# A change to a kernel

A Trainium2 kernel in Tile for eight cores. Each change is traced through the code before it is run; then its result is given, and at the end why.

## The inputs

From the reference program:

~~~python
kernel_name = 'mk_decoder_preln_d1_seqx_r4_e17f54'
~~~

The reference program's inputs, by name, type and shape, before any split over the cores:

~~~text
x: bfloat16 [4, 512, 512]
ctx_2048: bfloat16 [4, 512, 512]
L0_attn_wq: bfloat16 [512, 2048]
L0_attn_wk: bfloat16 [512, 512]
L0_attn_wv: bfloat16 [512, 512]
L0_attn_wo: bfloat16 [2048, 512]
L0_ffn_Wg: bfloat16 [512, 8]
L0_ffn_W1: bfloat16 [8, 512, 704]
L0_ffn_W3: bfloat16 [8, 512, 704]
L0_ffn_W2: bfloat16 [8, 704, 512]
L0_ffn_sw1: bfloat16 [512, 704]
L0_ffn_sw3: bfloat16 [512, 704]
L0_ffn_sw2: bfloat16 [704, 512]
~~~

## The kernel

This version passes the check below.

~~~python
import numpy as np
import ml_dtypes
import concourse.bass as bass
from concourse import mybir
from concourse.masks import make_identity
from concourse.replica_groups import get_cc_xor_peer_info
from concourse.libnrt import logical_to_physical_core_id, get_dma_mask_from_physical, CoreAddress
F32 = mybir.dt.float32
BF = mybir.dt.bfloat16
I32 = mybir.dt.int32
U32 = mybir.dt.uint32
AF = mybir.ActivationFunctionType
ALU = mybir.AluOpType
AX = mybir.AxisListType
POOL = mybir.EngineType.Pool
SPLIT = 2.0 ** 20
SUBN = 1.5 * 2.0 ** 14
GRP = [list(range(8))]
PAIR = [[0, 1], [2, 3], [4, 5], [6, 7]]
MT = [128, 128, 128, 128, 96, 96]
MO = [0, 128, 256, 384, 512, 608]
def input_shard_spec():
    b = ("core_a", "core_b")
    a = ("core_a", "core_b", "hbm")
    return {
        "x": (b, None, None),
        "ctx_2048": (b, None, None),
        "L0_attn_wq": (None, "hbm"),
        "L0_attn_wk": (None, "hbm"),
        "L0_attn_wv": (None, "hbm"),
        "L0_attn_wo": ("hbm", None),
        "L0_ffn_W1": (a, None, None),
        "L0_ffn_W3": (a, None, None),
        "L0_ffn_W2": (a, None, None),
    }
def _rope_table():
    pos = np.arange(512, dtype=np.float32)
    fr = (10000.0 ** (-np.arange(0, 64, 2, dtype=np.float32) / 64)).astype(np.float32)
    th = np.outer(fr, pos).astype(np.float32)
    cs = np.stack([np.cos(th), np.sin(th)], 1)
    return np.tile(cs, (4, 1, 1)).astype(ml_dtypes.bfloat16)
class _InOrder:
    def __init__(self, tc, eng):
        self.tc, self.eng, self.on = tc, eng, False
    def __getattr__(self, name):
        fn = getattr(self.eng, name)
        def call(*a, **k):
            ins = fn(*a, **k)
            return self.tc.keep_in_program_order(ins) if self.on else ins
        return call
def kernel(tc, ins, outs):
    nc = tc.nc
    G, SP = nc.gpsimd, nc.sync
    T, S, V = _InOrder(tc, nc.tensor), _InOrder(tc, nc.scalar), _InOrder(tc, nc.vector)
    pin = tc.keep_in_program_order
    pid = nc.partition_id(engines=[mybir.EngineType.DVE])
    par = pid % 2
    with (
        tc.sbuf_pool(name="cst", bufs=1) as cst,
        tc.sbuf_pool(name="big", bufs=1) as big,
        tc.sbuf_pool(name="wrk", bufs=2) as wrk,
        tc.sbuf_pool(name="sml", bufs=4) as sml,
        tc.psum_pool(name="psA", bufs=2) as psA,
        tc.psum_pool(name="psB", bufs=2) as psB,
        tc.psum_pool(name="psC", bufs=2) as psC,
        tc.tile_pool(name="drm", bufs=1, space=bass.MemoryType.DRAM) as drm,
    ):
        xt = big.tile([128, 4, 512], BF, name="xt")
        xsrc = ins["x"][0].rearrange("(n p) d -> p n d", p=128)
        for t in range(4):
            SP.dma_start(out=xt[:, t], in_=xsrc[:, t])
        wk = big.tile([128, 4, 256], BF, name="wk")
        SP.dma_start(out=wk[:], in_=ins["L0_attn_wk"].rearrange("(n p) d -> p n d", p=128))
        cs = cst.tile([128, 2, 512], BF, name="cs")
        SP.dma_start(out=cs[:], in_=nc.inline_tensor(_rope_table(), name="ropetab")[:])
        wq = big.tile([128, 4, 1024], BF, name="wq", tag="wqsel")
        wqs = ins["L0_attn_wq"].rearrange("(n p) d -> p n d", p=128)
        for t in range(4):
            SP.dma_start(out=wq[:, t], in_=wqs[:, t])
        wv = big.tile([128, 4, 256], BF, name="wv")
        SP.dma_start(out=wv[:], in_=ins["L0_attn_wv"].rearrange("(n p) d -> p n d", p=128))
        cx = big.tile([128, 4, 512], BF, name="cx")
        SP.dma_start(out=cx[:], in_=ins["ctx_2048"][0].rearrange("(n p) d -> p n d", p=128))
        wo = big.tile([128, 8, 512], BF, name="wo")
        SP.dma_start(out=wo[:], in_=ins["L0_attn_wo"].rearrange("(n p) d -> p n d", p=128))
        wg = cst.tile([128, 4, 16], BF, name="wg")
        SP.dma_start(out=wg[:, :, 0:8], in_=ins["L0_ffn_Wg"].rearrange("(n p) d -> p n d", p=128))
        def load_ffn(nm, a1, a3, a2):
            w1 = big.tile([128, 4, 704], BF, name=nm + "1")
            pin(SP.dma_start(out=w1[:], in_=a1.rearrange("(n p) d -> p n d", p=128)))
            w3 = big.tile([128, 4, 704], BF, name=nm + "3")
            pin(SP.dma_start(out=w3[:], in_=a3.rearrange("(n p) d -> p n d", p=128)))
            w2 = big.tile([128, 6, 512], BF, name=nm + "2")
            pin(SP.dma_start(out=w2[:, 0:4], in_=a2[0:512].rearrange("(n p) d -> p n d", p=128)))
            pin(SP.dma_start(out=w2[0:96, 4:6], in_=a2[512:704].rearrange("(n p) d -> p n d", p=96)))
            return w1, w3, w2
        ones = cst.tile([128, 512], BF, name="ones")
        V.memset(ones[:], 1.0)
        wrm = psC.tile([128, 512], F32, name="mm")
        for _ in range(17):
            T.matmul(wrm[:], lhsT=ones[:, 0:128], rhs=ones[:], start=True, stop=True)
        ident = cst.tile([128, 128], BF, name="ident")
        make_identity(nc, ident[:])
        vx = big.tile([128, 4, 4, 65], BF, name="vx")
        def rsqrt(y, var, n, eps=1e-5):
            vh = sml.tile([128, n], F32, name="vh%d" % n)
            V.tensor_scalar(vh[:], var, eps, 0.5, ALU.add, ALU.mult)
            V.tensor_scalar(y.bitcast(I32), vh[:].bitcast(I32), -0.5, float(0x5F3759DF - (1 << 22)), ALU.mult, ALU.add)
            for _ in range(2):
                t = sml.tile([128, n], F32, name="nt%d" % n)
                if n == 1:
                    V.scalar_tensor_tensor(t[:], y, vh[:], y, ALU.mult, ALU.mult)
                else:
                    V.tensor_tensor(t[:], y, y, ALU.mult)
                    V.tensor_tensor(t[:], t[:], vh[:], ALU.mult)
                V.scalar_tensor_tensor(y, t[:], 1.5, y, ALU.subtract, ALU.mult)
            return vh
        def ln_stats(src):
            st = sml.tile([128, 6], F32, name="st")
            V.bn_stats(st[:], src)
            mv = sml.tile([128, 2], F32, name="mv")
            V.bn_aggr(mv[:], st[:])
            return mv
        def transpose4(src, dst, both=True, pool=0):
            ps_, nm_ = ((psC, "mm"), (psB, "pv"), (psA, "big"))[pool]
            tp = ps_.tile([128, 4, 128], BF, name=nm_)
            for k in range(4):
                T.transpose(tp[:, k], src[:, k * 128:(k + 1) * 128], ident[:])
            if both == "act":
                S.copy(dst, tp[:])
            elif both:
                S.copy(dst[:, 0:2], tp[:, 0:2])
                V.tensor_copy(dst[:, 2:4], tp[:, 2:4])
            else:
                V.tensor_copy(dst, tp[:])
        def e4m3_round(q, d, a, b):
            V.scalar_tensor_tensor(d[:, a:b], q[:, a:b], SPLIT, q[:, a:b], ALU.mult, ALU.subtract)
            V.scalar_tensor_tensor(q[:, a:b], q[:, a:b], SPLIT, d[:, a:b], ALU.mult, ALU.subtract)
            V.tensor_scalar(q[:, a:b], q[:, a:b], SUBN, SUBN, ALU.add, ALU.subtract)
        eps = cst.tile([128, 1], F32, name="eps")
        V.memset(eps[:], 1e-5)
        junk = cst.tile([128, 2], F32, name="junk")
        S.activation(junk[:, 0:1], eps[:], AF.Sqrt)
        xnT = big.tile([128, 4, 512], BF, name="xnT", tag="xnh")
        mv4 = cst.tile([128, 4, 2], F32, name="mv4")
        for t in range(4):
            st = sml.tile([128, 6], F32, name="st")
            V.bn_stats(st[:], xt[:, t])
            V.bn_aggr(mv4[:, t], st[:])
        rs4 = cst.tile([128, 4], F32, name="rs4")
        S.activation(rs4[:], mv4[:, :, 1], AF.Sqrt, bias=eps[:])
        pin(S.activation(junk[:, 1:2], eps[:], AF.Exp))
        V.reciprocal(rs4[:], rs4[:])
        for t in range(4):
            xn = wrk.tile([128, 512], BF, name="xn", bufs=4)
            V.tensor_scalar(xn[:], xt[:, t], mv4[:, t, 0:1], rs4[:, t:t + 1], ALU.subtract, ALU.mult)
            tp = (psC, psB)[t // 2].tile([128, 4, 128], BF, name=("mm", "pv")[t // 2])
            for k in range(4):
                T.transpose(tp[:, k], xn[:, k * 128:(k + 1) * 128], ident[:])
            (S.copy, V.tensor_copy)[t // 2](xnT[:, :, t * 128:(t + 1) * 128], tp[:])
        def proj_rope(lhs, outA, outB):
            ps = psA.tile([128, 2, 512], F32, name="big")
            for hf in range(2):
                for k in range(4):
                    T.matmul(ps[:, hf], lhsT=lhs(k, hf), rhs=xnT[:, k], start=(k == 0), stop=(k == 3))
            ab = wrk.tile([128, 2, 512], BF, name="ab")
            S.copy(ab[:], ps[:])
            c = wrk.tile([128, 2, 512], BF, name="rc")
            s = wrk.tile([128, 2, 512], BF, name="rsn")
            V.tensor_mul(c[:], ab[:], cs[:, 0:1].to_broadcast([128, 2, 512]))
            V.tensor_mul(s[:], ab[:], cs[:, 1:2].to_broadcast([128, 2, 512]))
            V.tensor_sub(outA, c[:, 0], s[:, 1])
            V.tensor_add(outB, c[:, 1], s[:, 0])
        kAB = big.tile([128, 2, 512], BF, name="kAB", tag="kx")
        wkp = big.tile([128, 4, 2, 128], BF, name="wkp")
        wk5 = wk[:].rearrange("p k (g h d) -> p k g h d", g=4, h=2)
        for h in range(2):
            G.tensor_copy(wkp[:, :, h].rearrange("p k (g d) -> p k g d", g=4), wk5[:, :, :, h])
        identf = cst.tile([128, 128], F32, name="identf")
        iot8 = cst.tile([128, 8], F32, name="iot8")
        G.iota(iot8[:], pattern=[[1, 8]], base=0, channel_multiplier=0, allow_small_or_imprecise_dtypes=True)
        own1 = cst.tile([128, 1], F32, name="own1")
        V.tensor_copy(own1[:], iot8[:, bass.ds(par, 1)])
        own0 = cst.tile([128, 1], F32, name="own0")
        V.tensor_scalar(own0[:], own1[:], -1.0, 1.0, ALU.mult, ALU.add)
        V.tensor_copy(identf[:], ident[:])
        V.memset(wg[:, :, 8:9], 1.0 / 512.0)
        ca = cst.tile([128, 16], F32, name="ca")
        proj_rope(lambda k, hf: wkp[:, k, hf], kAB[:, 0], kAB[:, 1])
        qAB = big.tile([128, 2, 2, 4, 256], BF, name="qAB", tag="qx")
        wqp = big.tile([128, 4, 8, 128], BF, name="wqp", tag="wqx")
        for k in range(4):
            (V.tensor_copy if k == 3 else G.tensor_copy)(
                wqp[:, k].rearrange("p c (g d) -> p c g d", g=4), wq[:, k].rearrange("p (g c d) -> p c g d", g=4, c=8))
        def q_mm(half, jp, ps, parts):
            for jj, hf in parts:
                for k in range(4):
                    T.matmul(ps[:, jj, hf], lhsT=wqp[:, k, 4 * jp + 2 * jj + hf], rhs=xnT[:, k, 256 * half:256 * half + 256],
                             start=(k == 0), stop=(k == 3))
        def q_rope(half, jp, ps):
            tk = slice(256 * half, 256 * half + 256)
            ab = wrk.tile([128, 2, 2, 256], BF, name="ab")
            S.copy(ab[:], ps[:])
            c = wrk.tile([128, 2, 2, 256], BF, name="rc")
            s = wrk.tile([128, 2, 2, 256], BF, name="rsn")
            for z, dst in ((0, c), (1, s)):
                V.tensor_mul(dst[:].rearrange("p j h t -> p (j h) t"), ab[:].rearrange("p j h t -> p (j h) t"),
                             cs[:, z, tk].unsqueeze(1).to_broadcast([128, 4, 256]))
            V.tensor_sub(qAB[:, 0, half, 2 * jp:2 * jp + 2], c[:, :, 0], s[:, :, 1])
            V.tensor_add(qAB[:, 1, half, 2 * jp:2 * jp + 2], c[:, :, 1], s[:, :, 0])
        HALVES = ((0, 0), (0, 1), (1, 0), (1, 1))
        T.on = S.on = V.on = True
        for half, jp in ((0, 0), (0, 1), (1, 0), (1, 1)):
            qp = psA.tile([128, 2, 2, 256], F32, name="big")
            q_mm(half, jp, qp, HALVES)
            q_rope(half, jp, qp)
        G.memset(vx[:, :, :, 64:65], 1.0)
        def v_proj(t):
            if True:
                ps = psC.tile([128, 256], F32, name="mm")
                for k in range(4):
                    T.matmul(ps[:], lhsT=xnT[:, k, t * 128:(t + 1) * 128], rhs=wv[:, k], start=(k == 0), stop=(k == 3))
                S.copy(vx[:, t, :, 0:64], ps[:].rearrange("p (g d) -> p g d", g=4))
        pts, ob, oTs = {}, {}, {}
        QI = {1: 0, 3: 1, 0: 2, 2: 3}
        rcs = cst.tile([128, 4, 16], F32, name="rcs")
        KBS = {qb: [qb] + list(range(qb)) for qb in range(4)}
        def scores(qb, kb, gp, warm=0, wide=True):
            if gp == 0:
                pts[qb, kb] = wrk.tile([128, 4, 4, 128], BF, name="pt", bufs=8)
            qs = slice(qb % 2 * 128, qb % 2 * 128 + 128)
            sp = psA.tile([128, 2, 512], F32, name="big")
            for _ in range(warm):
                T.matmul(sp[:, 0], lhsT=ones[:, 0:128], rhs=ones[:], start=True, stop=True)
            for gl in range(2 if wide else 0):
                r = slice(64 * gl, 64 * gl + 64)
                T.matmul(sp[:, gl], lhsT=k2[r, gp, kb * 128:(kb + 1) * 128], rhs=q2[r, gp, qb // 2, :, qs],
                         start=True, stop=True, tile_position=(64 * gl, 0))
            for hf in range(0 if wide else 2):
                for g in (2 * gp, 2 * gp + 1):
                    r = slice(32 * g, 32 * g + 32)
                    T.matmul(sp[:, g % 2], lhsT=kAB[r, hf, kb * 128:(kb + 1) * 128],
                             rhs=qAB[r, hf, qb // 2, :, qs], start=(hf == 0), stop=(hf == 1),
                             tile_position=(32 * g, 0))
            sl = pts[qb, kb][:, 2 * gp:2 * gp + 2]
            S.activation(sl.rearrange("p a j q -> p (a j q)"), sp[:].rearrange("p a q -> p (a q)"), AF.Exp, scale=0.125)
            if kb == qb:
                s8 = sl.rearrange("p a j q -> p (a j) q")
                with tc.high_priority():
                    G.affine_select(out=s8, in_=s8, compare_op=ALU.is_ge, fill=0.0, base=0,
                                    pattern=[[0, 8], [1, 128]], channel_multiplier=-1)
        def attn_pv(qb, *gs):
            if 0 in gs:
                ob[qb] = wrk.tile([128, 16, 64], BF, name="o", bufs=2)
            for g in gs:
                pv = psB.tile([128, 4, 65], F32, name="pv")
                for j in range(4):
                    for kb in KBS[qb]:
                        T.matmul(pv[:, j], lhsT=pts[qb, kb][:, g, j], rhs=vx[:, kb, g], start=(kb == qb), stop=(kb == KBS[qb][-1]))
                rc = rcs[:, QI[qb], 4 * g:4 * g + 4]
                V.reciprocal(rc, pv[:, :, 64])
                V.tensor_tensor(ob[qb][:, 4 * g:4 * g + 4], pv[:, :, 0:64], rc.unsqueeze(2).to_broadcast([128, 4, 64]), ALU.mult)
        def attn_tr(qb, *hs, both=False, pool=0):
            if 0 in hs:
                oTs[qb] = wrk.tile([128, 8, 128], BF, name="oT")
            o2 = ob[qb][:].rearrange("p h d -> p (h d)")
            for h in hs:
                transpose4(o2[:, 512 * h:512 * h + 512], oTs[qb][:, 4 * h:4 * h + 4], both=both, pool=pool)
        wps = {}
        def attn_wo(qb, *cs_, add=True, alloc=True):
            if 0 in cs_ and alloc:
                wps[qb] = psC.tile([128, 512], F32, name="mm")
            for c in cs_:
                T.matmul(wps[qb][:], lhsT=oTs[qb][:, c], rhs=wo[:, c], start=(c == 0), stop=(c == 7))
            if 7 in cs_:
                attn_fin({3: 0, 1: 0, 2: 1, 0: 1}[qb], {3: 0, 2: 0, 1: 1, 0: 1}[qb], wps[qb], add)
        part = [big.tile([128, 2, 512], BF, name=f"part{i}") for i in range(2)]
        acc = [big.tile([128, 512], F32, name=f"acc{i}") for i in range(2)]
        def attn_fin(i, slot, ps, add=True):
            S.copy(part[i][:, slot], ps[:])
            if add:
                attn_acc(i, slot, ps)
        def attn_acc(i, slot, ps):
            own = (own1, own0)[slot]
            if slot == 1:
                xo = xt[:].rearrange("p a d -> p (a d)")[:, bass.ds((par * 2 + (1 - i)) * 512, 512)]
                V.scalar_tensor_tensor(acc[i][:], ps[:], own[:], xo, ALU.mult, ALU.add)
            else:
                V.scalar_tensor_tensor(acc[i][:], ps[:], own[:], acc[i][:], ALU.mult, ALU.add)
        recvs = [big.tile([128, 512], BF, name=f"recv{i}") for i in range(2)]
        def exchange(i):
            recv = recvs[i]
            with tc.collective(replica_groups=GRP, shared_outs=[recv[:]], sems=1, alternate_barrier_sems=True) as cc:
                (r,) = cc.sems
                for arm in tc.SwitchCoreId([POOL], n=512):
                    p = get_cc_xor_peer_info(arm.logical, 1, node_id_4=arm.node_id_4)
                    cc.remote_dma(recv[:], part[i][:, arm.logical % 2], remote_sem=r, pid=p.peer_pid,
                                  routing_id=p.peer_routing_id, dma_engine_mask=p.peer_dma_mask)
                cc.wait_inc(r, 16, acquire=[recv[:]])
        x2 = big.tile([128, 2, 512], F32, name="x2")
        x3 = [big.tile([128, 512], BF, name=f"x3_{i}") for i in range(2)]
        x3T = big.tile([128, 4, 256], BF, name="x3T")
        rs3 = cst.tile([128, 2], F32, name="rs3")
        l8 = cst.tile([128, 2, 8], F32, name="l8")
        m8 = cst.tile([128, 2, 8], F32, name="m8")
        oh = cst.tile([128, 2, 8], BF, name="oh")
        xall = [big.tile([128, 8, 512], BF, name=f"xall{i}", tag=("wqx", "qx")[i]) for i in range(2)]
        ohall = cst.tile([128, 8, 16], BF, name="ohall")
        hS = big.tile([128, 6, 256], BF, name="hS")
        s2 = [dict(), dict()]
        def std_of(var):
            sd = sml.tile([128, 1], F32, name="sd")
            S.activation(sd[:], var, AF.Sqrt, bias=eps[:])
            return sd
        def s2_x1(i):
            x1 = wrk.tile([128, 512], F32, name="x1")
            (G, V)[i].tensor_tensor(x1[:], acc[i][:], recvs[i][:], ALU.add)
            s2[i]["x1"] = x1
        def s2_stats(i):
            s2[i]["mv"] = ln_stats(s2[i]["x1"][:])
        def s2_center(i):
            x1, mv = s2[i]["x1"], s2[i]["mv"]
            if i:
                s2[i]["sd"] = std_of(mv[:, 1:2])
                s2_x1b(i)
            xc = wrk.tile([128, 512], F32, name="xc", tag="rsn")
            V.tensor_scalar(xc[:], x1[:], mv[:, 0:1], None, ALU.subtract)
            am = sml.tile([128, 4], F32, name="am")
            cl = sml.tile([128, 1], F32, name="cl")
            if i:
                V.tensor_scalar(cl[:], s2[i]["sd"][:], 1e-4, None, ALU.mult)
            V.tensor_reduce(am[:], xc[:].rearrange("p (b k) -> p b k", b=4), axis=AX.X, op=ALU.max,
                            apply_absolute_value=True)
            s2[i].update(xc=xc, am=am, cl=cl)
        def s2_scale(i):
            am, cl, mv = s2[i]["am"], s2[i]["cl"], s2[i]["mv"]
            rs = sml.tile([128, 1], F32, name="rs")
            if not i:
                vh = rsqrt(rs[:], mv[:, 1:2], 1)
                V.tensor_scalar(cl[:], vh[:], rs[:], 2e-4, ALU.mult, ALU.mult)
            ainv = sml.tile([128, 4], F32, name="ainv")
            V.tensor_scalar(ainv[:], am[:], cl[:], 1.0 / 448.0, ALU.max, ALU.mult)
            asc = sml.tile([128, 4], F32, name="asc")
            V.reciprocal(asc[:], ainv[:])
            dsc = sml.tile([128, 4], F32, name="dsc")
            if not i:
                V.tensor_scalar(dsc[:], ainv[:], rs[:], None, ALU.mult)
            s2[i].update(ainv=ainv, asc=asc, rs=rs, dsc=dsc, dq=wrk.tile([128, 4, 128], BF, name="adq", tag="o", bufs=2))
        def s2_mul(i, *bs):
            xc, asc = s2[i]["xc"], s2[i]["asc"]
            for b in bs:
                xb = xc[:, b * 128:(b + 1) * 128]
                V.tensor_scalar(xb, xb, asc[:, b:b + 1], None, ALU.mult)
        def s2_split(i, a, b):
            xc = s2[i]["xc"]
            c = wrk.tile([128, 512], F32, name="qc", tag="rc")
            d = wrk.tile([128, 512], F32, name="qd", tag="ab")
            V.tensor_scalar(c[:, a:b], xc[:, a:b], SPLIT + 1.0, None, ALU.mult)
            pin(G.tensor_tensor(d[:, a:b], c[:, a:b], xc[:, a:b], ALU.subtract))
            pin(G.tensor_tensor(xc[:, a:b], c[:, a:b], d[:, a:b], ALU.subtract))
        def s2_subn(i, a, b):
            xq = s2[i]["xc"][:, a:b]
            V.tensor_scalar(xq, xq, SUBN, SUBN, ALU.add, ALU.subtract)
        def s2_roundB():
            xc, asc = s2[1]["xc"], s2[1]["asc"]
            d = wrk.tile([128, 256], F32, name="qdl", tag="qdl", bufs=1)
            x4 = xc[:, 256:512].rearrange("p (b k) -> p b k", b=2)
            pin(G.tensor_tensor(x4, x4, asc[:, 2:4].unsqueeze(2).to_broadcast([128, 2, 128]), ALU.mult))
            s2_mul(1, 0, 1)
            s2_subn(0, 0, 512)
            s2_deq(0, 0, 1, 2, 3)
            s2_split(1, 256, 512)
            V.scalar_tensor_tensor(d[:], xc[:, 0:256], SPLIT, xc[:, 0:256], ALU.mult, ALU.subtract)
            V.scalar_tensor_tensor(xc[:, 0:256], xc[:, 0:256], SPLIT, d[:], ALU.mult, ALU.subtract)
            s2_subn(1, 0, 256)
            V.reciprocal(s2[1]["rs"][:], s2[1]["sd"][:])
            V.tensor_scalar(s2[1]["dsc"][:], s2[1]["ainv"][:], s2[1]["rs"][:], None, ALU.mult)
            s2_deq(1, 0, 1)
            s2_dT(0, both=False)
            s2_lg(0)
            s2_xattn(0, 0, 1)
            s2_subn(1, 256, 512)
            s2_deq(1, 2, 3)
        def s2_x1b(i):
            x1b = wrk.tile([128, 512], BF, name="x1b")
            S.copy(x1b[:], s2[i]["x1"][:])
            s2[i]["x1b"] = x1b
        def s2_deq(i, *bs):
            dq, xc, dsc = s2[i]["dq"], s2[i]["xc"], s2[i]["dsc"]
            for b in bs:
                xb = xc[:, b * 128:(b + 1) * 128]
                if b < 3 + (1 - i):
                    S.activation(dq[:, b], xb, AF.Copy, scale=dsc[:, b:b + 1])
                else:
                    V.tensor_scalar(dq[:, b], xb, dsc[:, b:b + 1], None, ALU.mult)
        def s2_x1T(i):
            x1T = wrk.tile([128, 4, 128], BF, name="x1T", tag="oT")
            transpose4(s2[i]["x1b"][:], x1T[:], both="act")
            s2[i]["x1T"] = x1T
        def s2_dT(i, both=True):
            dT = wrk.tile([128, 4, 128], BF, name="dT")
            transpose4(s2[i]["dq"][:].rearrange("p b k -> p (b k)"), dT[:], both=both)
            s2[i]["dT"] = dT
        def s2_lg(i):
            x1T, dT = s2[i]["x1T"], s2[i]["dT"]
            lg = psB.tile([128, 16], F32, name="pv")
            for k in range(4):
                T.matmul(lg[:, 0:9], lhsT=x1T[:, k], rhs=wg[:, k, 0:9], start=(k == 0), stop=False)
            for k in range(4):
                T.matmul(lg[:, 0:9], lhsT=dT[:, k], rhs=gw[:, k, 0:9], start=False, stop=(k == 3))
            s2[i]["lg"] = lg
        def s2_xattn(i, *ks):
            if 0 in ks:
                s2[i]["ps"] = psC.tile([128, 512], F32, name="mm")
            ps = s2[i]["ps"]
            for k in ks:
                T.matmul(ps[:], lhsT=s2[i]["dT"][:, k], rhs=wT[:, k], start=(k == 0), stop=(k == 3))
        def s2_gates():
            nm = sml.tile([128, 2], F32, name="nm2")
            i8 = sml.tile([128, 2, 8], U32, name="i8")
            ixf = sml.tile([128, 2], F32, name="ixf")
            L = [(1 - i, s2[i]["lg"]) for i in range(2)]
            for lt, lg in L:
                V.tensor_scalar(nm[:, lt:lt + 1], lg[:, 8:9], -1.0, None, ALU.mult)
            for lt, lg in L:
                V.scalar_tensor_tensor(l8[:, lt], cw[:], nm[:, lt:lt + 1], lg[:, 0:8], ALU.mult, ALU.add)
            for lt, lg in L:
                V.max(m8[:, lt], l8[:, lt])
            for lt, lg in L:
                V.max_index(i8[:, lt], m8[:, lt], l8[:, lt])
            V.tensor_copy(ixf[:], i8[:, :, 0])
            for lt, lg in L:
                V.tensor_scalar(oh[:, lt], iot8[:], ixf[:, lt:lt + 1], None, ALU.is_equal)
        def s2_x2(i):
            lt = 1 - i
            if i:
                xa = wrk.tile([128, 512], F32, name="xa", tag="ab")
                S.copy(xa[:], s2[i]["ps"][:])
                pin(G.tensor_tensor(x2[:, lt], s2[i]["x1"][:], xa[:], ALU.add))
            else:
                V.tensor_tensor(x2[:, lt], s2[i]["x1"][:], s2[i]["ps"][:], ALU.add)
        def s2_x3a(i):
            s2[i]["mv3"] = ln_stats(x2[:, 1 - i])
            s2[i]["sd3"] = std_of(s2[i]["mv3"][:, 1:2])
        def s2_x3b(i):
            lt, mv, sd = 1 - i, s2[i]["mv3"], s2[i]["sd3"]
            V.reciprocal(rs3[:, lt:lt + 1], sd[:])
            V.tensor_scalar(x3[lt][:], x2[:, lt], mv[:, 0:1], rs3[:, lt:lt + 1], ALU.subtract, ALU.mult)
        def warm(n, pool=0):
            wm = psB.tile([128, 1, 512], F32, name="pv") if pool else psA.tile([128, 2, 512], F32, name="big")
            for _ in range(n):
                T.matmul(wm[:, 0], lhsT=ones[:, 0:128], rhs=ones[:], start=True, stop=True)
        def s2_x3T(lt):
            transpose4(x3[lt][:], x3T[:, :, lt * 128:lt * 128 + 128], both="act")
        ustr = cst.tile([128, 128], BF, name="ustr")
        G.memset(ustr[:], 1.0)
        G.affine_select(out=ustr[:], in_=ustr[:], compare_op=ALU.is_gt, fill=0.0, base=0,
                        pattern=[[1, 128]], channel_multiplier=-1)
        em = cst.tile([128, 8], F32, name="em")
        V.tensor_reduce(em[:], identf[:].rearrange("p (t e) -> p e t", e=8), axis=AX.X, op=ALU.add)
        tpre = cst.tile([128, 16, 8], BF, name="tpre")
        V.tensor_copy(tpre[:], em[:].unsqueeze(1).to_broadcast([128, 16, 8]))
        G.affine_select(out=tpre[:], in_=tpre[:], compare_op=ALU.is_gt, fill=0.0, base=0,
                        pattern=[[8, 16], [0, 8]], channel_multiplier=-1)
        iot = cst.tile([128, 256], BF, name="iot")
        G.iota(iot[:], pattern=[[1, 256]], base=1, channel_multiplier=0, allow_small_or_imprecise_dtypes=True)
        GRPS = ((0, 4, 128), (4, 6, 96))
        def ffn_mm(w1, w3, rhs, cols, grp):
            m0, m1, w = GRPS[grp]
            pp = (psA.tile([128, 2, 4, 128], F32, name="big") if grp == 0 else
                  psB.tile([128, 2, 2, 128], F32, name="pv"))
            for a, ww in enumerate((w1, w3)):
                for m in range(m0, m1):
                    for k in range(4):
                        T.matmul(pp[0:w, a, m - m0], lhsT=ww[:, k, MO[m]:MO[m] + w], rhs=rhs[:, k, cols],
                                 start=(k == 0), stop=(k == 3))
            return pp
        def act_th(pp, grp):
            m0, m1, w = GRPS[grp]
            n = m1 - m0
            th = wrk.tile([128, 4, 128], F32, name="th", tag="ab")
            S.activation(th[0:w, 0:n], pp[0:w, 0, 0:n], AF.Tanh, scale=0.5)
            return th
        def act_u(th, pp, grp):
            m0, m1, w = GRPS[grp]
            n = m1 - m0
            u = wrk.tile([128, 4, 128], F32, name="sg", tag="rc")
            V.scalar_tensor_tensor(u[0:w, 0:n], th[0:w, 0:n], 1.0, pp[0:w, 0, 0:n], ALU.add, ALU.mult)
            return u
        def act_h(u, pp, hT, cols, grp):
            m0, m1, w = GRPS[grp]
            n = m1 - m0
            V.scalar_tensor_tensor(hT[0:w, m0:m1, cols], u[0:w, 0:n], 0.5, pp[0:w, 1, 0:n], ALU.mult, ALU.mult)
        def ffn_act(pp, hT, cols, grp):
            act_h(act_u(act_th(pp, grp), pp, grp), pp, hT, cols, grp)
        def ffn_up(w1, w3, rhs, hT, cols):
            for grp in range(2):
                ffn_act(ffn_mm(w1, w3, rhs, cols, grp), hT, cols, grp)
        def ffn_down(w2, hT, c):
            ps = psC.tile([128, 512], F32, name="mm")
            for m in range(6):
                T.matmul(ps[:], lhsT=hT[0:MT[m], m, c * 128:(c + 1) * 128], rhs=w2[0:MT[m], m], start=(m == 0), stop=(m == 5))
            return ps
        rt = {}
        def count():
            oha = ohall[:].rearrange("p r f -> p (r f)")
            ct = psB.tile([128, 128], F32, name="pv")
            T.matmul(ct[:], lhsT=oha, rhs=ones[:, 0:128], start=True, stop=True)
            cnt = cst.tile([128, 128], BF, name="cnt")
            S.copy(cnt[:], ct[:])
            pos = psB.tile([128, 16, 8], F32, name="pv")
            T.matmul(pos[:].rearrange("p t e -> p (t e)"), lhsT=ustr[:], rhs=oha, start=True, stop=False)
            T.matmul(pos[:].rearrange("p t e -> p (t e)"), lhsT=cnt[:], rhs=tpre[:].rearrange("p t e -> p (t e)"), start=False, stop=True)
            rt.update(pos=pos)
        def ranks():
            pos = rt["pos"]
            pm = cst.tile([128, 16], F32, name="pm")
            V.scalar_tensor_tensor(pm[:].unsqueeze(1), pos[:].rearrange("p t e -> p e t")[:, bass.ds(pid, 1)], 1.0,
                                   ohall[:].rearrange("p r (l e) -> p e (r l)", e=8)[:, bass.ds(pid, 1)], ALU.add, ALU.mult)
            po = cst.tile([128, 2, 8], F32, name="po")
            V.tensor_tensor(po[:].rearrange("p l e -> p (l e)"), pos[:].rearrange("p t e -> p (t e)")[:, bass.ds(pid * 16, 16)],
                            oh[:].rearrange("p l e -> p (l e)"), ALU.mult)
            rt.update(pm=pm, po=po)
        tokv = cst.tile([128, 16, 2], BF, name="tokv")
        G.iota(tokv[:, :, 0], pattern=[[0, 16]], base=0, channel_multiplier=1, allow_small_or_imprecise_dtypes=True)
        G.iota(tokv[:, :, 1].rearrange("p (r l) -> p r l", l=2), pattern=[[128, 8], [1024, 2]], base=0, channel_multiplier=0, allow_small_or_imprecise_dtypes=True)
        GMAX = 1e26
        flags = {}
        def guard_ne(i):
            rr = rcs[:, 2 * i:2 * i + 2].rearrange("p a h -> p (a h)")
            cl = sml.tile([128, 32], F32, name="gcl")
            V.tensor_scalar(cl[:], rr, 1.0 / GMAX, GMAX, ALU.max, ALU.min)
            ne = sml.tile([128, 32], BF, name="gne")
            V.tensor_tensor(ne[:], cl[:], rr, ALU.not_equal)
            return ne
        def guard_flag(i, ne):
            cn = psB.tile([1, 32], F32, name="pv")
            T.matmul(cn[:], lhsT=ones[:, 0:1], rhs=ne[:], start=True, stop=True)
            fl = sml.tile([1, 1], I32, name="gfl")
            V.tensor_reduce(fl[:], cn[:], axis=AX.X, op=ALU.max)
            flags[i] = fl
        def exact_softmax(i):
            rv = nc.values_load(flags[i][0:1, 0:1], min_val=0, max_val=128)
            on = T.on
            T.on = S.on = V.on = False
            with tc.If(rv != 0):
                if i:
                    V.tensor_copy(s2[0]["x1"][:, 0:1], s2[0]["x1"][:, 0:1])
                go = wrk.tile([128, 1280], BF, name="go", tag="pt", bufs=8)
                scs = [wrk.tile([128, 512], F32, name="gsc", tag="pt", bufs=8) for _ in range(2)]
                pps = [wrk.tile([128, 2, 512], BF, name="gp", tag="pt", bufs=8) for _ in range(2)]
                for qb in (1 - i, 3 - i):
                    nk = (qb + 1) * 128
                    ob[qb] = go[:, 0:1024].rearrange("p (h d) -> p h d", h=16)
                    qj = go[:, 1024:1280].rearrange("p (a q) -> p a q", a=2)
                    with tc.For_i(0, 4, 1) as j:
                        V.tensor_copy(qj.unsqueeze(2), qAB[:, :, qb // 2, bass.ds(j, 1), qb % 2 * 128:qb % 2 * 128 + 128])
                        for g in range(4):
                            r = slice(32 * g, 32 * g + 32)
                            sp = psA.tile([128, 512], F32, name="big")
                            for hf in range(2):
                                T.matmul(sp[:, 0:nk], lhsT=qj[r, hf],
                                         rhs=kAB[r, hf, 0:nk], start=(hf == 0), stop=(hf == 1), tile_position=(32 * g, 0))
                            sc, pp = scs[g % 2], pps[g % 2]
                            S.copy(sc[:, 0:nk], sp[:, 0:nk])
                            G.affine_select(out=sc[:, nk - 128:nk], in_=sc[:, nk - 128:nk], compare_op=ALU.is_ge,
                                            fill=-3e38, base=0, pattern=[[-1, 128]], channel_multiplier=1)
                            mx = sml.tile([128, 1], F32, name="gmx")
                            V.tensor_reduce(mx[:], sc[:, 0:nk], axis=AX.X, op=ALU.max)
                            V.tensor_scalar(mx[:], mx[:], -0.125, None, ALU.mult)
                            p, pT = pp[:, 0], pp[:, 1].rearrange("p (k q) -> p k q", k=4)
                            S.activation(p[:, 0:nk], sc[:, 0:nk], AF.Exp, bias=mx[:], scale=0.125)
                            tp = psA.tile([128, 4, 128], BF, name="big")
                            for kb in range(qb + 1):
                                T.transpose(tp[:, kb], p[:, kb * 128:(kb + 1) * 128], ident[:])
                            V.tensor_copy(pT[:, 0:qb + 1], tp[:, 0:qb + 1])
                            pv = psB.tile([128, 65], F32, name="pv")
                            for kb in range(qb + 1):
                                T.matmul(pv[:], lhsT=pT[:, kb], rhs=vx[:, kb, g], start=(kb == 0), stop=(kb == qb))
                            rc = sml.tile([128, 1], F32, name="grc")
                            V.reciprocal(rc[:], pv[:, 64:65])
                            V.tensor_scalar(ob[qb][:, bass.ds(j + 4 * g, 1)].rearrange("p a d -> p (a d)"), pv[:, 0:64], rc[:], None, ALU.mult)
                    attn_tr(qb, 0, 1)
                    attn_wo(qb, *range(8), add=(qb < 2), alloc=(qb < 2))
            T.on = S.on = V.on = on
        V.tensor_reduce(ca[:], cx[:].rearrange("p n (b k) -> p (n b) k", b=4), axis=AX.X, op=ALU.max,
                        apply_absolute_value=True)
        scores(1, 1, 0, wide=False)
        v_proj(0)
        k2 = big.tile([128, 2, 512], BF, name="k2")
        q2 = big.tile([128, 2, 2, 4, 256], BF, name="q2")
        def widen(dst, src):
            for gp in range(2):
                for hf in range(2):
                    pin(SP.dma_start(out=dst[:, gp].rearrange("(a h) t -> h a t", h=2)[hf],
                                     in_=src[64 * gp:64 * gp + 64, hf]))
        q2f, qABf = q2[:].rearrange("p g b j t -> p g (b j t)"), qAB[:].rearrange("p h b j t -> p h (b j t)")
        widen(k2[:], kAB[:])
        for ts in (slice(0, 1024), slice(1024, 1536), slice(1536, 2048)):
            widen(q2f[:, :, ts], qABf[:, :, ts])
        sw = load_ffn("sw", ins["L0_ffn_sw1"], ins["L0_ffn_sw3"], ins["L0_ffn_sw2"])
        ew = load_ffn("ew", ins["L0_ffn_W1"][0], ins["L0_ffn_W3"][0], ins["L0_ffn_W2"][0])
        scores(1, 1, 1, wide=False)
        cwp = psB.tile([128, 8], F32, name="pv")
        for k in range(4):
            T.matmul(cwp[:], lhsT=ones[:, 0:128], rhs=wg[:, k, 0:8], start=(k == 0), stop=(k == 3))
        cw = cst.tile([128, 8], F32, name="cw")
        V.tensor_copy(cw[:], cwp[:])
        scores(1, 0, 0)
        v_proj(1)
        scores(1, 0, 1)
        v_proj(2)
        scores(0, 0, 0)
        v_proj(3)
        scores(0, 0, 1)
        wT = big.tile([128, 4, 512], BF, name="wT")
        cqa = big.tile([128, 4, 512], F32, name="cqa", tag="wqsel")
        cq, cdq = [], []
        def ctx_mul(n):
            q = cqa[:, n]
            G.tensor_tensor(q.rearrange("p (b k) -> p b k", b=4), cx[:, n].rearrange("p (b k) -> p b k", b=4),
                            csc[:, n * 4:n * 4 + 4].unsqueeze(2).to_broadcast([128, 4, 128]), ALU.mult)
            cq.append(q)
        def ctx_split(n):
            c = wrk.tile([128, 512], F32, name="cc", tag="rc")
            d = wrk.tile([128, 512], F32, name="cd", tag="x1")
            V.tensor_scalar(c[:], cq[n], SPLIT + 1.0, None, ALU.mult)
            pin(G.tensor_tensor(d[:], c[:], cq[n], ALU.subtract))
            pin(G.tensor_tensor(cq[n], c[:], d[:], ALU.subtract))
        def ctx_end(n):
            V.tensor_scalar(cq[n], cq[n], SUBN, SUBN, ALU.add, ALU.subtract)
            ctx_deq(n)
        def ctx_deq(n):
            dq = wrk.tile([128, 512], BF, name="cdq", tag="xn", bufs=4)
            G.tensor_tensor(dq[:].rearrange("p (b k) -> p b k", b=4), cq[n].rearrange("p (b k) -> p b k", b=4),
                            cinv[:, n * 4:n * 4 + 4].unsqueeze(2).to_broadcast([128, 4, 128]), ALU.mult)
            cdq.append(dq)
        ctd = {}
        def ctx_step(n, k):
            if k == 0:
                ctd[n] = wrk.tile([128, 512], F32, name="cd", tag="x1")
                V.scalar_tensor_tensor(ctd[n][:], cq[n], SPLIT, cq[n], ALU.mult, ALU.subtract)
            elif k == 1:
                V.scalar_tensor_tensor(cq[n], cq[n], SPLIT, ctd[n][:], ALU.mult, ALU.subtract)
            else:
                V.tensor_scalar(cq[n], cq[n], SUBN, SUBN, ALU.add, ALU.subtract)
                ctx_deq(n)
        def ctx_round(n):
            d = wrk.tile([128, 512], F32, name="cd", tag="x1")
            e4m3_round(cq[n], d, 0, 512)
            ctx_deq(n)
        attn_pv(1, 0)
        scores(3, 3, 0)
        attn_pv(1, 1)
        scores(3, 3, 1)
        cps = psC.tile([16, 128], F32, name="mm")
        T.transpose(cps[:], ca[:], identf[:])
        cm = cst.tile([16, 1], F32, name="cm")
        V.tensor_reduce(cm[:], cps[:], axis=AX.X, op=ALU.max)
        cmb = cst.tile([16, 128], F32, name="cmb")
        V.tensor_copy(cmb[:], cm[:].to_broadcast([16, 128]))
        attn_pv(1, 2)
        scores(3, 0, 0)
        attn_pv(1, 3)
        attn_tr(1, 0)
        scores(3, 0, 1)
        attn_pv(0, 0)
        cps2 = psC.tile([128, 16], F32, name="mm")
        T.matmul(cps2[:], lhsT=cmb[:], rhs=identf[0:16, 0:16], start=True, stop=True)
        cinv = cst.tile([128, 16], F32, name="cinv")
        V.tensor_scalar(cinv[:], cps2[:], 1e-6, 1.0 / 448.0, ALU.max, ALU.mult)
        csc = cst.tile([128, 16], F32, name="csc")
        V.reciprocal(csc[:], cinv[:])
        for n in range(4):
            ctx_mul(n)
        attn_tr(1, 1)
        scores(3, 1, 0)
        attn_pv(0, 1)
        attn_wo(1, 0, 1, 2)
        scores(3, 1, 1)
        attn_pv(0, 2)
        attn_wo(1, 3, 4, 5)
        scores(3, 2, 0)
        attn_pv(0, 3)
        attn_wo(1, 6, 7)
        ctx_step(0, 0)
        scores(3, 2, 1)
        attn_tr(0, 0)
        ctx_step(0, 1)
        scores(2, 2, 0)
        attn_tr(0, 1)
        ctx_step(0, 2)
        attn_pv(3, 0)
        scores(2, 2, 1)
        attn_wo(0, 0, 1, 2)
        ctx_step(1, 0)
        attn_pv(3, 1)
        scores(2, 0, 0)
        attn_wo(0, 3, 4, 5)
        ctx_step(1, 1)
        attn_pv(3, 2)
        scores(2, 0, 1)
        attn_wo(0, 6, 7)
        ctx_step(1, 2)
        attn_pv(3, 3)
        gne = guard_ne(0)
        scores(2, 1, 0)
        attn_tr(3, 0)
        guard_flag(0, gne)
        attn_tr(3, 1)
        scores(2, 1, 1)
        ctx_split(2)
        ctx_split(3)
        attn_wo(3, 0, 1, 2, 3, 4, 5, 6, 7, add=False)
        exact_softmax(0)
        exchange(0)
        attn_acc(0, 0, wps[3])
        warm(3, 1)
        attn_pv(2, 0, 1)
        ctx_end(2)
        ctx_end(3)
        attn_pv(2, 2, 3)
        attn_tr(2, 0, both="act", pool=2)
        gne = guard_ne(1)
        attn_tr(2, 1, both="act", pool=2)
        s2_x1(0)
        s2_stats(0)
        s2_center(0)
        attn_wo(2, 0, 1)
        guard_flag(1, gne)
        attn_wo(2, 2, 3)
        attn_wo(2, 4, 5, 6, 7, add=False)
        exact_softmax(1)
        exchange(1)
        one = sml.tile([128, 1], F32, name="one")
        V.tensor_scalar(one[:], s2[0]["x1"][:, 0:1], 0.0, 1.0, ALU.mult, ALU.add)
        std_of(one[:])
        s2_scale(0)
        x4 = s2[0]["xc"][:].rearrange("p (b k) -> p b k", b=4)
        pin(G.tensor_tensor(x4, x4, s2[0]["asc"][:].unsqueeze(2).to_broadcast([128, 4, 128]), ALU.mult))
        attn_acc(1, 0, wps[2])
        s2_split(0, 0, 512)
        s2_x1b(0)
        for n in range(4):
            transpose4(cdq[n][:], wT[:, :, n * 128:(n + 1) * 128], both="act", pool=n % 2)
            if n == 1:
                warm(6)
        gps = psB.tile([128, 4, 16], F32, name="pv")
        for k in range(4):
            for n in range(4):
                T.matmul(gps[:, k, 0:9], lhsT=cdq[n][:, k * 128:(k + 1) * 128], rhs=wg[:, n, 0:9], start=(n == 0), stop=(n == 3))
        gw = cst.tile([128, 4, 16], BF, name="gw")
        S.copy(gw[:, :, 0:9], gps[:, :, 0:9])
        s2_x1(1)
        s2_stats(1)
        s2_x1T(0)
        s2_center(1)
        s2_scale(1)
        warm(2)
        s2_x1T(1)
        warm(6)
        s2_roundB()
        s2_dT(1)
        s2_xattn(0, 2, 3)
        s2_x2(0)
        s2_x3a(0)
        s2_lg(1)
        s2_xattn(1, 0, 1, 2, 3)
        warm(9)
        s2_x2(1)
        s2_gates()
        x3all = drm.tile([2048, 512], BF, name="x3all")
        x3v = x3all[:].rearrange("(s r p) f -> s r p f", r=8, s=2)
        with tc.collective(replica_groups=GRP, shared_outs=[ohall[:], x3all[:]], sems=3,
                           alternate_barrier_sems=True) as cc:
            for r, dst, src, pat in zip(cc.sems, (ohall[:], x3v[1], x3v[0]),
                                        (oh[:].rearrange("p a e -> p (a e)"), x3[1][:], x3[0][:]), range(3)):
                if pat == 1:
                    s2_x3b(0)
                    s2_x3T(1)
                    count()
                    s2_x3a(1)
                if pat == 2:
                    f0 = ffn_mm(sw[0], sw[1], x3T, slice(128, 256), 0)
                    ranks()
                    s2_x3b(1)
                inc = cc.remote_dma_broadcast_einops(dst, src, remote_sem=r,
                                                     repeat="R p f -> S R p f" if pat else "R p f -> S p R f")
                if pat == 0:
                    cc.wait_inc(r, inc, acquire=[dst])
            for half, r in ((1, cc.sems[1]), (0, cc.sems[2])):
                cc.wait_inc(r, inc, acquire=[x3all[1024 * half:1024 * half + 1024]])
        c1 = slice(128, 256)
        def shared_down(lt):
            ps = ffn_down(sw[2], hS, lt)
            V.tensor_tensor(x2[:, lt], x2[:, lt], ps[:], ALU.add)
        pm, po = rt["pm"], rt["po"]
        sel = big.tile([128, 16, 256], BF, name="sel", tag="wqsel")
        c0 = slice(0, 128)
        f1 = ffn_mm(sw[0], sw[1], x3T, c1, 1)
        th0 = act_th(f0, 0)
        s2_x3T(0)
        ip = psC.tile([128, 2, 2], F32, name="mm")
        for t in range(16):
            (G.tensor_scalar if t % 4 == 2 else V.tensor_scalar)(sel[:, t], iot[:], pm[:, t:t + 1], None, ALU.is_equal)
            for c in range(2):
                T.matmul(ip[:, c], lhsT=sel[:, t, c * 128:(c + 1) * 128], rhs=tokv[:, t], start=(t == c == 0), stop=(t == 15 and c == 1))
        g1 = ffn_mm(sw[0], sw[1], x3T, c0, 1)
        th1 = act_th(f1, 1)
        u0 = act_u(th0, f0, 0)
        sidx = cst.tile([128, 2], U32, name="sidx")
        with nc.allow_low_precision(reason="integers below 2048"):
            V.tensor_reduce(sidx[:], ip[:], axis=AX.X, op=ALU.add)
        xg = big.tile([128, 2, 512], BF, name="xg")
        for c in range(2):
            G.indirect_dma_start(xg[:, c], None, x3all[:], bass.IndirectOffsetOnAxis(sidx[:, c:c + 1], 0))
        act_h(u0, f0, hS, c1, 0)
        for c in (1, 0):
            pin(G.memset(xall[c][:], 0.0))
        act_h(act_u(th1, f1, 1), f1, hS, c1, 1)
        ffn_act(g1, hS, c0, 1)
        g0 = ffn_mm(sw[0], sw[1], x3T, c0, 0)
        warm(2)
        xdT = big.tile([128, 4, 256], BF, name="xdT", tag="kx")
        transpose4(xg[:, 0], xdT[:, :, 0:128])
        ffn_act(g0, hS, c0, 0)
        hE = big.tile([128, 6, 256], BF, name="hE", tag="xnh")
        oeall = drm.tile([2048, 512], BF, name="oeall")
        oev = oeall[:].rearrange("(s r p) f -> s r p f", r=8, s=2)
        oe = [big.tile([128, 512], BF, name=f"oe{c}") for c in range(2)]
        with tc.collective(replica_groups=GRP, shared_outs=[oeall[:]], sems=1, alternate_barrier_sems=True) as cc:
            (r,) = cc.sems
            inc = 0
            cc_ = [slice(c * 128, c * 128 + 128) for c in range(2)]
            pp = [[None, None], [None, None]]
            for c, grp in ((0, 0), (0, 1), (1, 0), (1, 1)):
                pp[c][grp] = ffn_mm(ew[0], ew[1], xdT, cc_[c], grp)
                if c == grp == 0:
                    transpose4(xg[:, 1], xdT[:, :, 128:256])
                ffn_act(pp[c][grp], hE, cc_[c], grp)
                if c == 1:
                    ps = ffn_down(ew[2], hE, grp)
                    S.copy(oe[grp][:], ps[:])
                    inc += cc.remote_dma_broadcast_einops(oev[grp], oe[grp][:], remote_sem=r, repeat="R p f -> S R p f")
            shared_down(1)
            pn = cst.tile([128, 2], F32, name="pn")
            V.tensor_reduce(pn[:], po[:], axis=AX.X, op=ALU.add)
            ohf = cst.tile([128, 2, 8], F32, name="ohf")
            V.tensor_tensor(ohf[:], oh[:], iot8[:].unsqueeze(1).to_broadcast([128, 2, 8]), ALU.mult)
            en = cst.tile([128, 2], F32, name="en")
            V.tensor_reduce(en[:], ohf[:], axis=AX.X, op=ALU.add)
            kp = cst.tile([128, 2], F32, name="kp")
            V.tensor_scalar(kp[:], pn[:], 256.0, None, ALU.is_lt)
            V.tensor_scalar(pn[:], pn[:], 255.0, None, ALU.min)
            V.scalar_tensor_tensor(en[:], en[:], 128.0, pn[:], ALU.mult, ALU.add)
            V.tensor_scalar(pn[:], pn[:], 128.0, 896.0, ALU.is_ge, ALU.mult)
            V.tensor_tensor(pn[:], pn[:], en[:], ALU.add)
            fidx = cst.tile([128, 2], U32, name="fidx")
            V.tensor_copy(fidx[:], pn[:])
            gk = cst.tile([128, 2], F32, name="gk")
            for lt in range(2):
                nm = sml.tile([128, 1], F32, name="gnm")
                V.scalar_tensor_tensor(nm[:], m8[:, lt, 0:1], -1.0, rs3[:, lt:lt + 1], ALU.mult, ALU.mult)
                e8 = sml.tile([128, 8], F32, name="e8")
                es = sml.tile([128, 1], F32, name="es")
                S.activation(e8[:], l8[:, lt], AF.Exp, bias=nm[:], scale=rs3[:, lt:lt + 1], accum_out=es[:])
                gt_ = sml.tile([128, 1], F32, name="gt_")
                V.reciprocal(gt_[:], es[:])
                V.tensor_tensor(gk[:, lt:lt + 1], gt_[:], kp[:, lt:lt + 1], ALU.mult)
            shared_down(0)
            T.on = S.on = V.on = False
            cc.wait_inc(r, inc, acquire=[oeall[:]])
        fin = big.tile([128, 2, 512], BF, name="fin")
        gt = big.tile([128, 2, 512], BF, name="gt")
        for c in (1, 0):
            G.indirect_dma_start(gt[:, c], None, oeall[:], bass.IndirectOffsetOnAxis(fidx[:, c:c + 1], 0))
            V.scalar_tensor_tensor(fin[:, c], gt[:, c], gk[:, c:c + 1], x2[:, c], ALU.mult, ALU.add)
        with tc.collective(replica_groups=GRP, shared_outs=[xall[0][:], xall[1][:]], sems=4, alternate_barrier_sems=True) as cc:
            for arm in tc.SwitchCoreId([POOL], n=512):
                rank = arm.logical % 8
                peers = {x: get_cc_xor_peer_info(arm.logical, x, node_id_4=arm.node_id_4) for x in range(1, 8)}
                if rank == 0:
                    cc.wait_entry_barrier(synchronizes=[xall[0][:], xall[1][:]])
                for c in (1, 0):
                    if rank:
                        p = peers[rank]
                        cc.remote_dma(xall[c][:, rank], fin[:, c], remote_sem=cc.sems[2 * c + rank // 4], pid=p.peer_pid,
                                      routing_id=p.peer_routing_id, dma_engine_mask=p.peer_dma_mask)
                        continue
                    for far, xs in enumerate(((1, 2, 3), (4, 5, 6, 7))):
                        cc.wait_inc(cc.sems[2 * c + far], sum(bin(peers[x].peer_dma_mask).count("1") for x in xs),
                                    acquire=[xall[c][:, xs[0]:xs[-1] + 1]])
        od = outs[0][:, :, :].rearrange("b (n p) d -> p (b n) d", p=128).rearrange("p (n c) d -> c p n d", c=2)
        for c in (1, 0):
            S.dma_start(out=od[c][:, 0], in_=fin[:, c])
        for c in (1, 0):
            SP.dma_start(out=od[c][:, 1:4], in_=xall[c][:, 1:4])
            S.dma_start(out=od[c][:, 4:8], in_=xall[c][:, 4:8])
~~~

## The check

Each version is built for the chip and then run in the instruction-level simulator with its race detector on. The run must end, and the outputs must be finite and agree with the reference within bounds. A version can fail by a data race, a semaphore race, a deadlock, NaN or inf, wrong values, a read of memory that it has not written, or a refusal by the build. The simulator fills memory that was never written with NaN and refuses most reads of bytes that still belong to an earlier tile. Tile gives a tile its slot at its first write; tiles of one tag take their slots in the order in which the code first writes them, while other ready work may be reordered; a deadlock over slots is found when the kernel is built. The race detector takes semaphore waits and drains, with what follows from them, as order. Queue order serves between TensorE's matmuls and transposes, except in the row-tile case below; on another engine it does not order a compute instruction's write after an earlier compute instruction's read, whatever the distance. It also counts as data races, when nothing orders them, two engines on one PSUM bank and 32-partition quadrant, reads included; two matmuls from different row tiles of one tiling mode into one bank and quadrant; and two Pool instructions in which different Q7 cores both read or both write the same 16 partitions, the cores being counted from each operand's start partition. A wait on an engine's compute instruction covers its earlier compute instructions. Most reads of SBUF or PSUM bytes last written under another tensor's name are refused, padding included.

## Change 1, to the kernel above

~~~diff
--- before.py
+++ after.py
@@ -267,12 +267,12 @@
             for h in hs:
                 transpose4(o2[:, 512 * h:512 * h + 512], oTs[qb][:, 4 * h:4 * h + 4], both=both, pool=pool)
         wps = {}
-        def attn_wo(qb, *cs_, add=True, alloc=True):
+        def attn_wo(qb, *cs_, add=True, alloc=True, fin=True):
             if 0 in cs_ and alloc:
                 wps[qb] = psC.tile([128, 512], F32, name="mm")
             for c in cs_:
                 T.matmul(wps[qb][:], lhsT=oTs[qb][:, c], rhs=wo[:, c], start=(c == 0), stop=(c == 7))
-            if 7 in cs_:
+            if 7 in cs_ and fin:
                 attn_fin({3: 0, 1: 0, 2: 1, 0: 1}[qb], {3: 0, 2: 0, 1: 1, 0: 1}[qb], wps[qb], add)
         part = [big.tile([128, 2, 512], BF, name=f"part{i}") for i in range(2)]
         acc = [big.tile([128, 512], F32, name=f"acc{i}") for i in range(2)]
@@ -551,7 +551,8 @@
                 pps = [wrk.tile([128, 2, 512], BF, name="gp", tag="pt", bufs=8) for _ in range(2)]
                 for qb in (1 - i, 3 - i):
                     nk = (qb + 1) * 128
-                    ob[qb] = go[:, 0:1024].rearrange("p (h d) -> p h d", h=16)
+                    if qb != 3:
+                        ob[qb] = go[:, 0:1024].rearrange("p (h d) -> p h d", h=16)
                     qj = go[:, 1024:1280].rearrange("p (a q) -> p a q", a=2)
                     with tc.For_i(0, 4, 1) as j:
                         V.tensor_copy(qj.unsqueeze(2), qAB[:, :, qb // 2, bass.ds(j, 1), qb % 2 * 128:qb % 2 * 128 + 128])
@@ -580,8 +581,9 @@
                             rc = sml.tile([128, 1], F32, name="grc")
                             V.reciprocal(rc[:], pv[:, 64:65])
                             V.tensor_scalar(ob[qb][:, bass.ds(j + 4 * g, 1)].rearrange("p a d -> p (a d)"), pv[:, 0:64], rc[:], None, ALU.mult)
-                    attn_tr(qb, 0, 1)
-                    attn_wo(qb, *range(8), add=(qb < 2), alloc=(qb < 2))
+                    if qb != 3:
+                        attn_tr(qb, 0, 1, pool=2)
+                        attn_wo(qb, *range(8), add=(qb < 2), alloc=(qb < 2))
             T.on = S.on = V.on = on
         V.tensor_reduce(ca[:], cx[:].rearrange("p n (b k) -> p (n b) k", b=4), axis=AX.X, op=ALU.max,
                         apply_absolute_value=True)
@@ -685,42 +687,44 @@
         attn_wo(1, 6, 7)
         ctx_step(0, 0)
         scores(3, 2, 1)
+        ctx_step(0, 1)
         attn_tr(0, 0)
-        ctx_step(0, 1)
         scores(2, 2, 0)
         attn_tr(0, 1)
         ctx_step(0, 2)
+        attn_wo(0, 0, 1, 2)
         attn_pv(3, 0)
         scores(2, 2, 1)
-        attn_wo(0, 0, 1, 2)
-        ctx_step(1, 0)
         attn_pv(3, 1)
         scores(2, 0, 0)
-        attn_wo(0, 3, 4, 5)
+        attn_pv(3, 2)
+        attn_pv(3, 3)
+        scores(2, 0, 1)
+        gne = guard_ne(0)
+        attn_wo(0, 3)
+        guard_flag(0, gne)
+        scores(2, 1, 0)
+        ctx_split(2)
+        attn_wo(0, 4, 5)
+        scores(2, 1, 1)
+        attn_wo(0, 6, 7, fin=False)
+        exact_softmax(0)
+        attn_tr(3, 0)
+        attn_tr(3, 1)
+        attn_pv(2, 0)
+        S.copy(part[1][:, 1], wps[0][:])
+        attn_acc(1, 1, wps[0])
+        ctx_step(1, 0)
+        attn_wo(3, 0, 1, 2, 3, 4, 5, 6, 7, add=False)
+        exchange(0)
         ctx_step(1, 1)
-        attn_pv(3, 2)
-        scores(2, 0, 1)
-        attn_wo(0, 6, 7)
-        ctx_step(1, 2)
-        attn_pv(3, 3)
-        gne = guard_ne(0)
-        scores(2, 1, 0)
-        attn_tr(3, 0)
-        guard_flag(0, gne)
-        attn_tr(3, 1)
-        scores(2, 1, 1)
-        ctx_split(2)
+        attn_acc(0, 0, wps[3])
+        attn_pv(2, 1)
         ctx_split(3)
-        attn_wo(3, 0, 1, 2, 3, 4, 5, 6, 7, add=False)
-        exact_softmax(0)
-        exchange(0)
-        attn_acc(0, 0, wps[3])
-        warm(3, 1)
-        attn_pv(2, 0, 1)
-        ctx_end(2)
-        ctx_end(3)
         attn_pv(2, 2, 3)
         attn_tr(2, 0, both="act", pool=2)
+        ctx_step(1, 2)
+        ctx_end(2)
         gne = guard_ne(1)
         attn_tr(2, 1, both="act", pool=2)
         s2_x1(0)
@@ -735,6 +739,7 @@
         one = sml.tile([128, 1], F32, name="one")
         V.tensor_scalar(one[:], s2[0]["x1"][:, 0:1], 0.0, 1.0, ALU.mult, ALU.add)
         std_of(one[:])
+        ctx_end(3)
         s2_scale(0)
         x4 = s2[0]["xc"][:].rearrange("p (b k) -> p b k", b=4)
         pin(G.tensor_tensor(x4, x4, s2[0]["asc"][:].unsqueeze(2).to_broadcast([128, 4, 128]), ALU.mult))
~~~

### Trace

1. Hunks in order.
 - `attn_wo` gains `fin=True`, which gates `attn_fin`.
 - In `exact_softmax`, `ob[3]` is no longer rebound to `go`. For `qb == 3` the transposes and wo matmuls inside the If go, and the others use `pool=2` (tag `big`, psA).
 - The main schedule is reordered. `attn_pv(3, 1)` to `attn_pv(3, 3)` and `guard_ne(0)` come earlier, `attn_wo(0,...)` is cut into four calls, the last with `fin=False`, and `exact_softmax(0)` precedes `attn_tr(3,*)`. `attn_pv(2,0)` and the finish of `wps[0]` follow the If. `exchange(0)` comes after `ctx_step(1,0)`, and the ctx steps move. `warm(3, 1)` goes.
 - `ctx_end(3)` moves after `exchange(1)`.
 - Tags touched: `mm` (2), `big` (2), `pv` (2), `pt` (8), `o` (2), `oT` (2), `x1` (2), `rc` (2), `xn` (4). No collective or shape changes.

2. `fin`. The parameter is local to `attn_wo`; the later `fin = big.tile(...)` is another variable. `attn_wo(0, 6, 7, fin=False)` skips `attn_fin(1, 1, wps[0], True)`, which would be `S.copy(part[1][:, 1], ps)` and `attn_acc(1, 1, ps)`. Both appear by hand as `S.copy(part[1][:, 1], wps[0][:])` and `attn_acc(1, 1, wps[0])`. The indices agree: qb 0 maps to i=1, slot 1.

3. Does `wps[0]` still name the right tile then? If(0) runs qb 1 and 3; it rebinds `wps[1]` only. `wps[0]` is rebound in If(1), long after. The name holds.

4. Slots of `mm` around If(0). First writes in order: `cps`, `cps2`, `wps[1]`, two tp of `attn_tr(0,*)`, `wps[0]`, the `wps[1]` of the If, two tp of `attn_tr(3,*)`, `wps[3]`. `wps[0]` lives from `attn_wo(0, 0, 1, 2)` to `attn_acc(1, 1, wps[0])`. In the If, `wps[1]` takes the other slot and ends with its own `attn_fin`. After it, tp(3,0) takes that slot and V's copy frees it; tp(3,1) takes it again. Slots come from a free pool, so no rotation forces tp(3,1) onto `wps[0]`.

5. Can `wps[3]` block? V in program order runs copy(3,0), copy(3,1), the two ops of `attn_pv(2,0)`, then `attn_acc(1,1)`. T runs both transposes, pv(2,0), then wo(3). Each V op needs only earlier T work, and `attn_acc(1,1)` also S's copy from `wps[0]`, written just before it, so a slot is free for `wps[3]`. There is no cycle.

6. S and V both read `wps[0]`, one bank. Is that a bank race? The pair is the one inside `attn_fin`, with the same dependencies; Tile's bank tracking orders any two engines on one bank of a tile. The Trainium skill's PSUM page makes concurrent reads by two engines a collision, and the generated semaphore between them is what prevents it.

7. Slots of `pt`. First writes: (1,1), (1,0), (0,0), (3,3), (3,0), (3,1), (3,2), (2,2) fill 8. (2,0) takes one freed by `attn_pv(1,3)`, and (2,1) another. At If(0), `attn_pv(3,3)` has run, so only (2,2), (2,0) and (2,1) live. `go`, two `gsc` and two `gp` make 3+5 = 8. It fits exactly, because `attn_pv(2, 0)` stays after the If and `attn_pv(3,*)` before it.

8. Slots of `o`: `ob[1]`, `ob[0]`, `ob[3]`, `ob[2]`. `ob[3]` is first written at `attn_pv(3,0)`, after `attn_tr(1,1)` read `ob[1]`. `ob[2]` at `attn_pv(2,0)` needs the slot of `ob[0]`, read last by `attn_tr(0,1)`, which is earlier. `adq` comes after `attn_tr(2,1)`. No wait goes backwards.

9. `ob[3]` in the If. With `qb == 3`, V writes `ob[qb][:, bass.ds(j + 4 * g, 1)]`; j 0..3 and g 0..3 give heads 0..15, all 16 of `[128, 16, 64]`. The tile was already written by `attn_pv(3,0..3)`, so on the untaken path `attn_tr(3,0)` still reads written data. On the taken path it reads the recomputed heads. `attn_wo(3, ..., add=False)` then feeds `part[0][:, 0]`, and `attn_acc(0, 0, wps[3])` follows. The If no longer needs its own wo for qb 3, since that work now lies after it.

10. qb 1 in the If: `oTs[1]` and `wps[1]` are new and `attn_fin(0,1)` rewrites `part[0][:, 1]` and `acc[0]`, before `exchange(0)` and `attn_acc(0,0)`. Slots of `oT`: the earlier `oTs[1]` is done after `attn_wo(1, 6, 7)`, and `oTs[0]` is done after `attn_wo(0, 6, 7, ...)`, both before the If. `oTs[3]` follows with a free slot.

11. `pool=2` in `attn_tr`: `psA.tile([128, 4, 128], BF, name="big")`, 1 KiB per partition in a slot of two banks, the shape `attn_tr(2, 0, both="act", pool=2)` uses. V copies from PSUM to SBUF, which is legal. Does it meet row-tiled `sp` matmuls in the bank? The slot passes only after `S.copy(sc...)` or the V copy has read it, so a semaphore separates them. In If(1), `wps[2]` and the new `wps[0]` fill `mm`, with no tp beside them now.

12. `guard_ne(0)` reads `rcs[:, 0:2]`. QI gives qb 1 → 0 and qb 3 → 1; all eight reciprocals precede it. `flags[0]` is set by `guard_flag` before `exact_softmax(0)` loads it.

13. `x1` slots. First writes: cd(0), cd of split 2, `ctd[1]`, cd of split 3, then `x1` of s2. cd(0) frees at `ctx_step(0, 1)`. `ctd[1]` is written before `exchange(0)` and last read at `ctx_step(1, 1)` after it. Split 3's d needs one of two slots: split 2's, freed by its second G op, or that of `ctd[1]`. The G ops of split 2 need only V's `c` and `cq[2]`, so they do not wait on the exchange.

14. Order of `cdq.append`: `ctx_step(0, 2)`, `ctx_step(1, 2)`, `ctx_end(2)`, `ctx_end(3)`, thus n = 0,1,2,3. The wT loop and the `gps` loop index `cdq[n]` after all four. A wrong list order is excluded.

15. `ctx_end(3)` after `exchange(1)`: V rounds `cq[3]`, finished by split 3's pinned G ops; G writes `cdq[3]`, the fourth `xn` slot. The exchange needs `part[1]`, with slot 1 from `wps[0]` and slot 0 from `wps[2]`, neither depending on it. The order closes.

16. Exchange inputs: `part[0][:, 0]` and `part[0][:, 1]` are written before `exchange(0)`. `acc[1]` gets slot 1 before `attn_acc(1, 0, wps[2])`; If(1) redoes slot 1 in between. `warm(3, 1)` only filled time; its removal takes no wait that others used.

17. Weighing: no fault was met. The riskiest places are `wps[0]` held across If(0) with two `mm` slots, and `pt` at exactly 8. The lines closing them are `attn_tr(qb, 0, 1, pool=2)` with the free slot of step 4, and `attn_pv(3, 3)` before the If. The forecast is a pass, with a slot deadlock as the remaining risk.

Verdict before the run: it passes the check (chance of passing: 84 in 100).

### Result

The version passed the check.

## Why change 1 passed

A near version deadlocked:

~~~text
concourse.bass_interp.DeadlockException: Deadlock detected!
Tile mm_910 (needed by I-806, BassTileConditionalBlock from kernel.py::546) is waiting for a slot of tag 'mm' (without tag= or offset=, a tile's tag is its name) of pool 'psC' (bufs=2); only 1 of that tag's slots is held (by mm_670), but this control-flow block can't start until as many are free as its body uses.
If the tiles on a line above must be live at the same time, raise bufs= for their tag or give some of them another tag.
Core 0, ins I-1048, InstMatmult from kernel.py::48 deadlocked waiting for instruction I-970, InstTensorScalarPtr from kernel.py::48 to complete in instruction I-1048
[cut]
~~~

From that version to this one:

~~~diff
--- before.py
+++ after.py
@@ -583,5 +583,5 @@
                             V.tensor_scalar(ob[qb][:, bass.ds(j + 4 * g, 1)].rearrange("p a d -> p (a d)"), pv[:, 0:64], rc[:], None, ALU.mult)
                     if qb != 3:
-                        attn_tr(qb, 0, 1)
+                        attn_tr(qb, 0, 1, pool=2)
                         attn_wo(qb, *range(8), add=(qb < 2), alloc=(qb < 2))
             T.on = S.on = V.on = on
~~~

The tight spot is tag `mm` of `psC`, which has two slots. `attn_wo(0, 6, 7, fin=False)` leaves `wps[0]` unread, because `S.copy(part[1][:, 1], wps[0][:])` and `attn_acc(1, 1, wps[0])` come after `exact_softmax(0)`. So one slot stays held across the If.

The near version's message states the deciding rule: the control-flow block "can't start until as many are free as its body uses". One slot was held by `mm_670`. That must be `wps[0]`, the only tile of `mm` written before If(0) and still read after it. One was free, so the body counted two. With `attn_tr(qb, 0, 1)` the default `pool=0` drew its two transposes from `mm`, besides the body's `wps[1]`. The holder's readers stand behind the block, and the block waits for the holder's slot. The printed chain is cut, so its full cycle is not shown.

`pool=2` sends those transposes to tag `big` of `psA`. The body then needs `mm` only for `wps[1]`, and one free slot is enough.

In the kernel before the change, `attn_wo(0, 6, 7)` finished `wps[0]` ahead of the If. The `mm` tile open across the If was `wps[3]`, which the body itself used.

On a chip. No chip run of this version is shown, and a pass in the simulator leaves that open.

The trace in hindsight. The forecast was right, by the right place: step 4 has `wps[0]` held across If(0), and step 17 names that place and `pool=2` as the line that closes it. The trace did not state that a block waits for all its slots before it starts; the message supplies that.

Step 4 is false in "`cps`, `cps2`, `wps[1]`": the transposes of `attn_tr(1, 0)` and `attn_tr(1, 1)` also take `mm`, before and after `cps2`.

Step 7 is false in "because `attn_pv(2, 0)` stays after the If". The count of 3+5 = 8 is right, but it rests on `attn_pv(3, 3)` coming before; moving `attn_pv(2, 0)` would free none of the three tiles, which `attn_pv(2, 2, 3)` still reads.

The pass settles the doubts about `pt` and `x1` slots.

To carry over. When a PSUM tile is newly kept open across a Tile If whose body does not use it, count the slots of its tag that the If's body uses, including those taken by helpers with a default pool, and compare them with what is left free at the block's start.
